# A change to a kernel

A Trainium2 kernel in raw Bass. Each change is traced through the code before it is run; then its result is given, and at the end why.

## The inputs

From the reference program:

~~~python
kernel_name = 'mk_adj_preln_d1_adj_r2_b6136f'
_drawn_inputs = setup_inputs
def setup_inputs(seed: int=0):
    np.random.seed(seed)
    _w = jnp.asarray
    def _rec_inputs():
        import jax
        import jax.numpy as jnp
        _gk = jax.random.key(seed)
        x = 0.0002141 + 1 * jax.random.normal(jax.random.fold_in(_gk, 1), (8192, 64), jnp.float32)
        _w = (1.0 + jnp.arange(8192, dtype=jnp.float32)) ** (-0.5)
        _w = _w / _w.mean()
        _pij = jnp.clip(0.000976562 * _w[:, None] * _w[None, :], 0.0, 1.0)
        _a = jax.random.uniform(jax.random.fold_in(_gk, 2), (8192, 8192)) < _pij
        _a = jnp.logical_or(_a, jnp.eye(8192, dtype=bool))
        _af = _a.astype(jnp.float32)
        _af = _af * jax.random.uniform(jax.random.fold_in(_gk, 3), (8192, 8192), jnp.float32, 0.05, 1)
        adj = _af
        return (x, adj)
    x, adj = _rec_inputs()
    def _L0_gnn_setup():
        import jax, jax.numpy as jnp
        import numpy as np
        N, D = (6144, 64)
        def _ggc(x, adj, W, wih, whh, bih, bhh):
            m = adj @ (x @ W)
            gi = m @ wih.T + bih
            gh = x @ whh.T + bhh
            i_r, i_z, i_n = jnp.split(gi, 3, axis=-1)
            h_r, h_z, h_n = jnp.split(gh, 3, axis=-1)
            r = jax.nn.sigmoid(i_r + h_r)
            z = jax.nn.sigmoid(i_z + h_z)
            n = jnp.tanh(i_n + r * h_n)
            return (1.0 - z) * n + z * x
        key = jax.random.key(seed)
        ks = jax.random.split(key, 8)
        s = 1.0 / np.sqrt(D)
        return {'x': jax.random.normal(ks[0], (N, D), jnp.float32), 'adj': jax.random.uniform(ks[1], (N, N), jnp.float32), 'W1': jax.random.normal(ks[2], (D, D), jnp.float32) * s, 'wih1': jax.random.normal(ks[3], (3 * D, D), jnp.float32) * s, 'whh1': jax.random.normal(ks[4], (3 * D, D), jnp.float32) * s, 'bih1': jnp.zeros((3 * D,), jnp.float32), 'bhh1': jnp.zeros((3 * D,), jnp.float32), 'W2': jax.random.normal(ks[5], (D, D), jnp.float32) * s, 'wih2': jax.random.normal(ks[6], (3 * D, D), jnp.float32) * s, 'whh2': jax.random.normal(ks[7], (3 * D, D), jnp.float32) * s, 'bih2': jnp.zeros((3 * D,), jnp.float32), 'bhh2': jnp.zeros((3 * D,), jnp.float32)}
    _L0_gnn_all = _L0_gnn_setup()
    _L0_gnn_in = {k: v for k, v in _L0_gnn_all.items() if k in ('W1', 'wih1', 'whh1', 'bih1', 'bhh1', 'W2', 'wih2', 'whh2', 'bih2', 'bhh2')}
    del _L0_gnn_all
    return {'x': x, 'adj': adj, 'L0_gnn_W1': _L0_gnn_in['W1'], 'L0_gnn_wih1': _L0_gnn_in['wih1'], 'L0_gnn_whh1': _L0_gnn_in['whh1'], 'L0_gnn_bih1': _L0_gnn_in['bih1'], 'L0_gnn_bhh1': _L0_gnn_in['bhh1'], 'L0_gnn_W2': _L0_gnn_in['W2'], 'L0_gnn_wih2': _L0_gnn_in['wih2'], 'L0_gnn_whh2': _L0_gnn_in['whh2'], 'L0_gnn_bih2': _L0_gnn_in['bih2'], 'L0_gnn_bhh2': _L0_gnn_in['bhh2']}
def setup_inputs(seed=0):
    import zlib
    import numpy as np
    out = dict(_drawn_inputs(seed))
    spreads = {'L0_gnn_bih1': (0.0, 0.328),
     'L0_gnn_bhh1': (0.0, 0.573),
     'L0_gnn_bih2': (0.0, 0.33),
     'L0_gnn_bhh2': (0.0, 0.543)}
    factors = {}
    for name, (base, spread) in spreads.items():
        noise = np.random.default_rng([zlib.crc32(name.encode()), seed]).standard_normal(out[name].shape)
        drawn = base * np.exp(spread * noise) if base else spread * noise
        out[name] = jnp.asarray(drawn.astype(out[name].dtype))
    for name, factor in factors.items():
        out[name] = (out[name] * factor).astype(out[name].dtype)
    return out
~~~

## The kernel

This version passes the check below.

~~~python
import concourse.bass as bass
from concourse import mybir
from contextlib import ExitStack
def adjacency_gru_two_layers(nc: bass.Bass, adj: bass.AP, x: bass.AP, x_feat: bass.AP, consts: bass.AP, out: bass.AP):
    fp32 = mybir.dt.float32
    ALU, ACT, AX = mybir.AluOpType, mybir.ActivationFunctionType, mybir.AxisListType
    N, D = 8192, 64
    P = 128
    BLK = 512
    HB = BLK // 2
    NB = N // BLK
    C = BLK // P
    RING = 7
    HOLD = 3
    EPS = 1e-5
    Y2, Y1 = slice(0, D), slice(D, 2 * D)
    LO, HI = slice(0, D), slice(D, 2 * D)
    WR, WZ, WN = ([slice(192 * l + 64 * g, 192 * l + 64 * (g + 1)) for l in range(2)] for g in range(3))
    WALL = [slice(0, 192), slice(192, 384)]
    WT = [slice(384, 448), slice(448, 512)]
    WIH = [slice(512, 704), slice(704, 896)]
    IDENT = slice(896, 1024)
    BIH, BHH = slice(1024, 1030), slice(1030, 1036)
    COLS = 1036
    PIECES = [(3, 4), (4, 6), (6, 9), (9, 13), (13, 16), (0, 3)]
    ORDER = [b for piece in PIECES for b in range(*piece)]
    def ahead(t):
        return list(range(t + HOLD, NB)) if t < NB else []
    def held(t):
        return list(range(t, min(t + HOLD, NB)))
    def due(t):
        return [i for i in range(t - 1, t - 1 - HOLD, -1) if i >= 0]
    later = [(i, j) for j in range(HOLD, NB - 2) for i in range(j - HOLD + 1)]
    AGAIN = []
    at = 0
    for t in range(NB + 1):
        n = [0, 0, 0, 0, 0, 1, 2, 3, 4, 5, 6, 7, 8, 9, 7, 8, 6][t]
        AGAIN.append(later[at:at + n])
        at += n
    assert at == len(later)
    LAST = [(15, []), (6, [14]), (7, [14]), (14, []), (8, [14]), (9, [14]), (13, []), (0, [14]), (10, [14]), (12, []),
            (1, [14]), (11, [14]), (2, [14]), (3, [14]), (4, [14]), (5, [14])]
    GATES_AFTER = [[]] * 2 + [[k] for k in range(NB - 5)] + [[NB - 5, NB - 4], [NB - 3], [NB - 2]]
    CATS = 3
    LEAD = 2
    GATES_AT, TURN_AT, DUE_AT = 2, 5, 6
    number = {}
    group = {}
    passing = {}
    def count_tile(layer, i, j, through_ring):
        number[layer, i, j] = len(number) + 1
        if through_ring:
            passing[layer, i, j] = len(passing)
    FORE_AT = [[] for t in range(NB + 1)]
    FORE_AT[1] = [(6, (15, 0)), (7, (14, 0)), (10, (13, 0)), (11, (12, 0)), (14, (11, 0))]
    FORE_AT[2] = [(6, (15, 1)), (7, (14, 1)), (10, (13, 1)), (11, (12, 1))]
    FORE_AT[3] = [(6, (15, 2)), (7, (14, 2)), (10, (13, 2))]
    EARLY = [tile for places in FORE_AT for place, tile in places]
    FORE_ROWS = sorted({tile[0] for tile in EARLY})
    TURN = []
    for t in range(NB + 1):
        single = [("one", t, j) for j in ahead(t)] + [("two", i, j) for i, j in AGAIN[t]]
        double = [("both", t, j) for j in range(t if t < NB else 0) if (t, j) not in EARLY]
        cut = len(single)
        order, free = single[:cut], single[cut:]
        for k, tile in enumerate(double):
            upto = len(free) if k + 1 == len(double) else round((k + 0.5) * len(free) / len(double))
            taken = len(order) - cut - k
            order += free[taken:upto] + [tile]
        if not double:
            order += free
        TURN.append(order)
        for place, tile in FORE_AT[t]:
            TURN[t].insert(place, ("fore",) + tile)
    for t in range(NB + 1):
        for n, (kind, i, j) in enumerate(TURN[t]):
            if n == DUE_AT and t < NB:
                for r in due(t):
                    group[r, t - 1] = len(group)
                    count_tile(2, r, t - 1, False)
            if kind in ("two", "fore"):
                group[i, j] = len(group)
            count_tile(2 if kind == "two" else 1, i, j, True)
        if t < NB:
            for j in held(t):
                count_tile(1, t, j, False)
    for row, before in LAST:
        cols = before + [NB - 1]
        group[row, cols[0]] = len(group)
        for j in cols:
            count_tile(2, row, j, row <= NB - 1 - HOLD or j < NB - 1)
    freed_by = [number[tile] for tile in passing]
    doubles = [(i, j) for t in range(NB) for kind, i, j in TURN[t] if kind == "both"]
    double_at = {tile: m for m, tile in enumerate(doubles)}
    def fores_before(t):
        return max([group[tile] + 1 for tile in EARLY if tile[0] == t], default=0)
    def hold_slot(i, j):
        k = j - i
        return k * (k + 1) // 2 + i % (k + 1)
    ctx = ExitStack()
    with ctx:
        def sb(name, shape, dt=fp32):
            return ctx.enter_context(nc.sbuf_tensor(name, shape, dt))
        def pb(name, shape):
            return ctx.enter_context(nc.psum_tensor(name, shape, fp32))
        def sem(name):
            return ctx.enter_context(nc.semaphore(name))
        y = sb("y", [P, NB, C, 2 * D])
        acc2 = sb("acc2", [P, NB, BLK])
        hs = sb("hs", [P, NB, HB])
        ring = sb("ring", [P, RING, C, BLK])
        hold = sb("hold", [P, HOLD * (HOLD + 1) // 2, C, BLK])
        cst = sb("cst", [P, COLS])
        sums = sb("sums", [P, 2, 3, 2, HB])
        terms = sb("terms", [P, 2, 4, 2, D])
        joint = sb("joint", [P, HB])
        shared = sb("shared", [P, HB])
        left_m = sb("left_m", [P, BLK])
        cat_pair = sb("cat_pair", [P, 2, BLK])
        m_up = sb("m_up", [P, BLK])
        rz_first = sb("rz_first", [P, 2, HB])
        n_first = sb("n_first", [P, HB])
        mix_first = sb("mix_first", [P, HB])
        ln_stat = sb("ln_stat", [P, 3, NB * C])
        eps = sb("eps", [P, 1])
        up = [pb(f"up{k}", [P, BLK]) for k in range(2)]
        low = [pb(f"low{k}", [P, BLK]) for k in range(2)]
        late = [pb(f"late{k}", [P, BLK]) for k in range(2)]
        hr = [pb("hr_ps", [P, BLK]), up[0]]
        iz = [pb("iz_ps", [P, BLK]), up[1]]
        N_PART, S_PART = slice(0, HB), slice(HB, BLK)
        t_ps = hr[0][:, S_PART]
        rz = [rz_first, sums[:, 0, 0]]
        n_gate = [n_first[:, :], sums[:, 0, 1, 0]]
        mix = [mix_first[:, :], sums[:, 0, 1, 1]]
        cat = [cat_pair[:, 0], cat_pair[:, 1], sums[:, 1, 0].rearrange("p c n -> p (c n)")]
        def gate_set(q):
            return q % 2 if q >= NB else 0
        def cat_of(q):
            return cat[q % 2 if q < NB else (q - NB) % CATS]
        def cat_freed(q):
            return q - 1 if q < NB + 2 else NB if q == NB + 2 else q - CATS + 1
        def quarters(tile):
            return tile[:, 0:2, 0:HB], tile[:, 2:4, 0:HB], tile[:, 0:2, HB:BLK], tile[:, 2:4, HB:BLK]
        x_tok = hs.rearrange("p b (c d) -> p (b c) d", d=D)
        squares = [acc2[:, 8 + 4 * k:10 + 4 * k, :].rearrange("p b (c d) -> p (b c) d", d=D) for k in range(2)]
        resid_slots = (HOLD * (HOLD + 1) // 2 - 1, HOLD * (HOLD - 1) // 2)
        resid = [hold[:, s].rearrange("p c (k n) -> p (c k) n", n=HB) for s in resid_slots]
        consts_in = sem("consts_in")
        x_in = [sem(f"x_in{k}") for k in range(len(PIECES))]
        ring_in = [sem(f"ring_in{k}") for k in range(RING)]
        hold_in = [sem(f"hold_in{k}") for k in range(HOLD * (HOLD + 1) // 2)]
        resid_in = [sem(f"resid_in{k}") for k in range(2)]
        out_written = sem("out_written")
        eps_set = sem("eps_set")
        x_centred = sem("x_centred")
        x_squared = sem("x_squared")
        squares_summed = sem("squares_summed")
        std_ready = sem("std_ready")
        h0_ready = sem("h0_ready")
        h0_flat = sem("h0_flat")
        h0_turned = sem("h0_turned")
        h0_kept = sem("h0_kept")
        w_multiplied = sem("w_multiplied")
        w_kept = sem("w_kept")
        bias_ready = sem("bias_ready")
        tile_done = sem("tile_done")
        terms_ready = sem("terms_ready")
        s1_ready = sem("s1_ready")
        s4_ready = sem("s4_ready")
        right_moved = sem("right_moved")
        shared_ready = sem("shared_ready")
        shared_moved = sem("shared_moved")
        low_kept = sem("low_kept")
        zeroed = sem("zeroed")
        up_moved = sem("up_moved")
        cat_lo = sem("cat_lo")
        cat_hi = sem("cat_hi")
        cat_m = sem("cat_m")
        n_done = sem("n_done")
        r_ready = sem("r_ready")
        z_ready = sem("z_ready")
        n_pre_ready = sem("n_pre_ready")
        n_ready = sem("n_ready")
        z_applied = sem("z_applied")
        mix_ready = sem("mix_ready")
        h1_turned = sem("h1_turned")
        h1_kept = sem("h1_kept")
        hs_kept = sem("hs_kept")
        late_added = sem("late_added")
        out_ready = sem("out_ready")
        dve_step = sem("dve_step")
        pool_step = sem("pool_step")
        block = ctx.enter_context(nc.Block())
        @block.sync
        def _(sp):
            def load_passing(layer, i, j):
                n = passing[layer, i, j]
                if n >= RING:
                    sp.wait_ge(tile_done, freed_by[n - RING])
                sp.dma_start(ring[:, n % RING], adj[i, j]).then_inc(ring_in[n % RING], 16)
            def load_x(k):
                b0, b1 = PIECES[k]
                sp.dma_start(x_tok[:, b0 * C:b1 * C, :], x[:, b0 * C:b1 * C, :]).then_inc(x_in[k], 16)
            load_x(0)
            for t in range(NB):
                for n, (kind, i, j) in enumerate(TURN[t]):
                    load_passing(2 if kind == "two" else 1, i, j)
                    if t == 0 and n + 1 < len(PIECES):
                        load_x(n + 1)
                    if t == 0 and n == 0:
                        sp.dma_start(cst[:, :], consts).then_inc(consts_in, 16)
                for j in held(t):
                    s = hold_slot(t, j)
                    before = t - (j - t + 1)
                    if before >= 0:
                        sp.wait_ge(tile_done, number[2, before, t - 1])
                    sp.dma_start(hold[:, s], adj[t, j]).then_inc(hold_in[s], 16)
            for kind, i, j in TURN[NB]:
                load_passing(2, i, j)
            for k, row in enumerate((NB - HOLD - 2, NB - HOLD - 1)):
                sp.wait_ge(tile_done, number[2, row, row + HOLD - 1])
                sp.dma_start(resid[k], x_feat[:, 8 * k:8 * k + 8, :]).then_inc(resid_in[k], 16)
            for row, before in LAST:
                for j in before + [NB - 1]:
                    if (2, row, j) in passing:
                        load_passing(2, row, j)
            for k, (row, before) in enumerate(LAST):
                sp.wait_ge(out_ready, k + 1)
                sp.dma_start(out[:, row, :], resid[row // 8][:, row % 8, :]).then_inc(out_written, 16)
            sp.wait_ge(out_written, 16 * NB)
        @block.gpsimd
        def _(pool):
            class Chain:
                n = 0
            def count(ins):
                Chain.n += 1
                ins.then_inc(pool_step, 1)
                return Chain.n
            def cat_state(q, row):
                if q >= 2:
                    pool.wait_ge(n_done, cat_freed(q))
                pool.tensor_copy(cat_of(q)[LO, 0:HB], hs[LO, row, :]).then_inc(cat_lo, 1)
            def column_terms(t, j):
                m = double_at[t, j]
                t1, t2, t3, t4 = (terms[:, m % 2, k] for k in range(4))
                b11, b12, b21, b22 = y[:, j, 0:2, Y2], y[:, j, 0:2, Y1], y[:, j, 2:4, Y2], y[:, j, 2:4, Y1]
                pool.wait_ge(h1_kept, j + 1)
                if m >= 2:
                    pool.wait_ge(tile_done, number[(1,) + doubles[m - 2]])
                at = count(pool.tensor_tensor(t1, b12, b11, ALU.subtract))
                pool.tensor_tensor(t3, b22, b12, ALU.subtract)
                pool.wait_ge(pool_step, at)
                at = count(pool.tensor_tensor(t2, b22, t1, ALU.subtract))
                pool.wait_ge(pool_step, at)
                pool.tensor_tensor(t4, t2, b21, ALU.subtract).then_inc(terms_ready, 1)
            def keep_state(t):
                pool.wait_ge(mix_ready, t + 1)
                pool.tensor_scalar(hs[:, t, :], mix[0], 0.0, None, ALU.max).then_inc(hs_kept, 1)
            pool.memset(eps[:, :], EPS).then_inc(eps_set, 1)
            pool.memset(acc2[:, 0, :], 0.0).then_inc(zeroed, 1)
            for k, (b0, b1) in enumerate(PIECES):
                pool.wait_ge(h0_ready, k + 1)
                pool.tensor_copy(x_tok[:, b0 * C:b1 * C, :], y[:, b0:b1, :, Y1].rearrange("p b c d -> p (b c) d"))\
                    .then_inc(h0_flat, 1)
            for t in FORE_ROWS:
                pool.memset(acc2[:, t, :], 0.0).then_inc(zeroed, 1)
            pool.wait_ge(h0_kept, NB)
            for t in range(NB):
                if t >= 1:
                    keep_state(t - 1)
                for kind, i, j in TURN[t]:
                    if kind == "both":
                        column_terms(i, j)
                cat_state(t, t)
            keep_state(NB - 1)
            pool.wait_ge(hs_kept, NB)
            for k, (row, before) in enumerate(LAST):
                cat_state(NB + k, row)
        @block.tensor
        def _(pe):
            def halves(acc, st, cols, tile, first=False):
                for c in range(C):
                    half = (LO, HI)[c % 2]
                    last = pe.matmul(acc[half, :], st[:, c, cols], tile[:, c, :], start=first and c < 2, stop=True,
                                     skip_group_check=True)
                return last
            def tile_of(layer, i, j):
                if (layer, i, j) in passing:
                    n = passing[layer, i, j]
                    pe.wait_ge(ring_in[n % RING], 16 * (n // RING + 1))
                    return ring[:, n % RING]
                s = hold_slot(i, j)
                pe.wait_ge(hold_in[s], 16 * (i // (j - i + 1) + 1))
                return hold[:, s]
            def ahead_product(t, j, first):
                tile = tile_of(1, t, j)
                halves(up[t % 2], y[:, j], Y1, tile, first=first).then_inc(tile_done, 1)
            def both_product(t, j):
                opens = (t, j - 1) in EARLY or j == 0
                m = double_at[t, j]
                if t >= 2 and opens:
                    pe.wait_ge(low_kept, t - 1)
                a11, a12, s1, a22 = quarters(tile_of(1, t, j))
                s3, s2, s4 = (sums[:, m % 2, k] for k in range(3))
                t1, t2, t3, t4 = (terms[:, m % 2, k] for k in range(4))
                b11, b21, b22 = y[:, j, 0:2, Y2], y[:, j, 2:4, Y2], y[:, j, 2:4, Y1]
                def product(bank, half, part, st, moving, first=False):
                    return pe.matmul(low[bank][half, part], st, moving, start=first, stop=True, skip_group_check=True)
                for u in range(2):
                    product(0, LO, N_PART, b11[:, u], a11[:, u], opens and u == 0)
                    product(0, HI, N_PART, b21[:, u], a12[:, u], opens and u == 0)
                pe.wait_ge(terms_ready, m + 1)
                product(1, LO, S_PART, t4[:, 0], a22[:, 0], opens)
                product(1, HI, S_PART, t4[:, 1], a22[:, 1], opens)
                pe.wait_ge(s1_ready, m + 1)
                for u in range(2):
                    product(1, LO, N_PART, t1[:, u], s1[:, u])
                    product(0, HI, S_PART, t3[:, u], s3[:, u])
                pe.wait_ge(s4_ready, m + 1)
                for u in range(2):
                    product(0, LO, S_PART, t2[:, u], s2[:, u])
                    last = product(1, HI, N_PART, b22[:, u], s4[:, u])
                last.then_inc(tile_done, 1)
            def fore_product(i, j):
                g = group[i, j]
                pe.wait_ge(late_added, g - 1)
                tile = tile_of(1, i, j)
                for c in range(C):
                    last = pe.matmul(late[g % 2][:, :], y[:, j, c, :], tile[:, c, :], start=c == 0, stop=True,
                                     skip_group_check=True)
                last.then_inc(tile_done, 1)
            def late_products(row, cols):
                g = group[row, cols[0]]
                if g >= 2:
                    pe.wait_ge(late_added, g - 1)
                for j in cols:
                    tile = tile_of(2, row, j) if j - row >= HOLD else hold[:, hold_slot(row, j)]
                    halves(late[g % 2], y[:, j], Y2, tile, first=j == cols[0]).then_inc(tile_done, 1)
            def gate_products(layer, q):
                pe.wait_ge(cat_lo, q + 1)
                pe.wait_ge(cat_hi, q + 1)
                pe.wait_ge(cat_m, q + 1)
                before = q - 1 if q > NB else q
                if before >= 1:
                    pe.wait_ge(z_ready, before)
                    pe.wait_ge(n_pre_ready, before)
                src, k = cat_of(q), gate_set(q)
                for bank, w in ((hr[k], WR), (iz[k], WZ)):
                    for h, half in enumerate((LO, HI)):
                        pe.matmul(bank[half, S_PART], cst[:, w[layer]], src[:, h * HB:(h + 1) * HB], start=True,
                                  stop=True, skip_group_check=True)
                for h, half in enumerate((LO, HI)):
                    pe.matmul(hr[k][half, N_PART], cst[LO, WN[layer]], src[LO, h * HB:(h + 1) * HB], start=True,
                              stop=True, skip_group_check=True)
                    last = pe.matmul(iz[k][half, N_PART], cst[HI, WN[layer]], src[HI, h * HB:(h + 1) * HB], start=True,
                                     stop=True, skip_group_check=True)
                last.then_inc(n_done, 1)
            def turn_h0(i):
                b = ORDER[i]
                pe.wait_ge(h0_flat, 1 + [b0 <= b < b1 for b0, b1 in PIECES].index(True))
                if i >= 1:
                    pe.wait_ge(h0_kept, i)
                for k in range(2):
                    last = pe.transpose(t_ps[:, k * P:(k + 1) * P], hs[:, b, k * P:(k + 1) * P], cst[:, IDENT])
                last.then_inc(h0_turned, 1)
            def turn_h1(t):
                pe.wait_ge(mix_ready, t + 1)
                for k in range(2):
                    last = pe.transpose(t_ps[:, k * P:(k + 1) * P], mix[0][:, k * P:(k + 1) * P], cst[:, IDENT])
                last.then_inc(h1_turned, 1)
            def combine_weights():
                pe.wait_ge(consts_in, 16)
                for layer in range(2):
                    pe.matmul(iz[0][HI, WALL[layer]], cst[LO, WT[layer]], cst[LO, WIH[layer]], start=True, stop=True)\
                        .then_inc(w_multiplied, 1)
            def due_products(t):
                pe.wait_ge(h1_kept, t)
                for i in due(t):
                    late_products(i, [t - 1])
            def step_of_chain(n, t):
                if t >= 1 and n == GATES_AT:
                    if t == 1:
                        pe.wait_ge(h0_kept, NB)
                        pe.wait_ge(w_kept, 1)
                    gate_products(0, t - 1)
                if t >= 1 and n == TURN_AT:
                    turn_h1(t - 1)
            for t in range(NB):
                for n, (kind, i, j) in enumerate(TURN[t]):
                    step_of_chain(n, t)
                    if t >= 1 and n == DUE_AT:
                        due_products(t)
                    if kind == "one":
                        if t == 0:
                            pe.wait_ge(h0_ready, 1 + [b0 <= j < b1 for b0, b1 in PIECES].index(True))
                        ahead_product(t, j, n == 0)
                        if t == 0:
                            if n == 0:
                                combine_weights()
                                pe.wait_ge(w_kept, 1)
                            turn_h0(n)
                    elif kind == "two":
                        late_products(i, [j])
                    elif kind == "fore":
                        fore_product(i, j)
                    else:
                        both_product(t, j)
                for n, j in enumerate(held(t)):
                    if t == 0:
                        pe.wait_ge(h0_ready, len(PIECES))
                    ahead_product(t, j, n == 0 and not ahead(t))
                    if t == 0:
                        turn_h0(len(ahead(0)) + n)
            for n, (kind, i, j) in enumerate(TURN[NB]):
                step_of_chain(n, NB)
                late_products(i, [j])
            pe.wait_ge(h1_kept, NB)
            for k, (row, before) in enumerate(LAST):
                late_products(row, before + [NB - 1])
                for g in GATES_AFTER[k]:
                    gate_products(1, NB + g)
            gate_products(1, 2 * NB - 1)
        @block.scalar
        def _(act):
            def keep_h0(i):
                act.wait_ge(h0_turned, i + 1)
                act.activation(hs[:, ORDER[i], :], t_ps, ACT.Copy).then_inc(h0_kept, 1)
            def cat_state(q, row):
                if q >= 2:
                    act.wait_ge(n_done, cat_freed(q))
                act.activation(cat_of(q)[LO, HB:BLK], hs[HI, row, :], ACT.Copy).then_inc(cat_hi, 1)
            def sigmoids(layer, q):
                k = gate_set(q)
                before = q - 1 if q > NB else q
                act.wait_ge(n_done, q + 1)
                if before >= 1:
                    act.wait_ge(n_pre_ready, before)
                col = BIH.start + 3 * layer
                act.activation(rz[k][:, 0, :], hr[k][:, S_PART], ACT.Sigmoid, bias=cst[:, col:col + 1]).then_inc(r_ready, 1)
                if before >= 1:
                    act.wait_ge(z_applied, before)
                act.activation(rz[k][:, 1, :], iz[k][:, S_PART], ACT.Sigmoid, bias=cst[:, col + 1:col + 2])\
                    .then_inc(z_ready, 1)
            def tanh(layer, q):
                act.wait_ge(n_pre_ready, q + 1)
                col, gate = BIH.start + 3 * layer + 2, n_gate[gate_set(q)]
                act.activation(gate, gate, ACT.Tanh, bias=cst[:, col:col + 1]).then_inc(n_ready, 1)
            def move_joint(t):
                act.wait_ge(tile_done, number[1, t, t - 1])
                if t >= 2:
                    act.wait_ge(low_kept, t - 1)
                act.activation(joint[:, :], low[0][:, S_PART], ACT.Copy).then_inc(right_moved, 1)
                act.wait_ge(shared_ready, t)
                act.activation(shared[HI, :], shared[LO, :], ACT.Copy).then_inc(shared_moved, 1)
            act.wait_ge(eps_set, 1)
            kept = 0
            for k, (b0, b1) in enumerate(PIECES + [PIECES[-1]]):
                if k < len(PIECES):
                    part, sq = slice(b0 * C, b1 * C), squares[k % 2]
                    act.wait_ge(x_centred, k + 1)
                    act.activation(sq[:, 0:(b1 - b0) * C, :], x_tok[:, part, :], ACT.Square).then_inc(x_squared, 1)
                    act.wait_ge(squares_summed, k + 1)
                    act.activation(ln_stat[:, 2, part], ln_stat[:, 2, part], ACT.Sqrt, bias=eps[:, :], scale=1.0 / D)\
                        .then_inc(std_ready, 1)
                if k == 1:
                    act.wait_ge(w_multiplied, 2)
                    act.activation(cst[HI, 0:384], iz[0][HI, 0:384], ACT.Copy).then_inc(w_kept, 1)
                if k >= 1:
                    for _ in range(*PIECES[k - 1]):
                        keep_h0(kept)
                        kept += 1
            act.wait_ge(h0_kept, NB)
            act.wait_ge(bias_ready, 1)
            for t in range(NB):
                cat_state(t, t)
                if t >= 1:
                    move_joint(t)
                act.wait_ge(tile_done, number[1, t, held(t)[-1]])
                if t >= 1:
                    act.wait_ge(cat_m, t)
                act.activation(m_up[HI, :], up[t % 2][LO, :], ACT.Copy).then_inc(up_moved, 1)
                sigmoids(0, t)
                tanh(0, t)
                act.wait_ge(h1_turned, t + 1)
                act.activation(y[:, t, :, Y2], t_ps.rearrange("p (c d) -> p c d", d=D), ACT.Relu)\
                    .then_inc(h1_kept, 1)
            act.wait_ge(hs_kept, NB)
            for k, (row, before) in enumerate(LAST):
                cat_state(NB + k, row)
                act.wait_ge(late_added, group[row, (before + [NB - 1])[0]] + 1)
                act.wait_ge(cat_m, NB + k)
                act.activation(m_up[HI, :], acc2[LO, row, :], ACT.Copy).then_inc(up_moved, 1)
                for g in GATES_AFTER[k]:
                    sigmoids(1, NB + g)
                    tanh(1, NB + g)
            sigmoids(1, 2 * NB - 1)
            tanh(1, 2 * NB - 1)
        @block.vector
        def _(dve):
            class Chain:
                n = 0
            def count(ins):
                Chain.n += 1
                ins.then_inc(dve_step, 1)
                return Chain.n
            def step(ins):
                dve.wait_ge(dve_step, count(ins))
            def add_late(row, cols):
                g = group[row, cols[0]]
                dve.wait_ge(tile_done, number[2 if cols[0] >= row else 1, row, cols[-1]])
                if cols[0] < row:
                    dve.wait_ge(zeroed, 1 + len(FORE_ROWS))
                elif row == 0:
                    dve.wait_ge(zeroed, 1)
                else:
                    dve.wait_ge(low_kept, row)
                if g >= 1:
                    dve.wait_ge(late_added, g)
                dve.tensor_tensor(acc2[:, row, :], late[g % 2][:, :], acc2[:, row, :], ALU.add).then_inc(late_added, 1)
            def block_sums(t, j):
                m, n = double_at[t, j], passing[1, t, j]
                a11, a12, a21, a22 = quarters(ring[:, n % RING])
                s3, s2, s4 = (sums[:, m % 2, k] for k in range(3))
                dve.wait_ge(ring_in[n % RING], 16 * (n // RING + 1))
                if m >= 2:
                    dve.wait_ge(tile_done, number[(1,) + doubles[m - 2]])
                at = count(dve.tensor_tensor(s3, a11, a21, ALU.subtract))
                dve.tensor_tensor(a21, a21, a22, ALU.add).then_inc(s1_ready, 1)
                dve.wait_ge(dve_step, at)
                step(dve.tensor_tensor(s2, a22, s3, ALU.subtract))
                dve.tensor_tensor(s4, a12, s2, ALU.subtract).then_inc(s4_ready, 1)
            def join_low(t):
                fore = t in FORE_ROWS
                part2 = acc2[:, t, :]
                dve.wait_ge(tile_done, number[1, t, t - 1])
                dve.wait_ge(right_moved, t)
                step(dve.tensor_tensor(joint[LO, :], low[0][LO, N_PART], joint[LO, :], ALU.add))
                dve.tensor_tensor(shared[LO, :], low[1][LO, N_PART], joint[LO, :], ALU.add).then_inc(shared_ready, 1)
                if not fore:
                    dve.tensor_tensor(part2[:, S_PART], joint[:, :], low[1][:, S_PART], ALU.subtract)
                    dve.tensor_copy(part2[:, N_PART], low[0][:, N_PART])
                dve.wait_ge(shared_moved, t)
                dve.tensor_tensor(left_m[HI, N_PART], low[1][HI, N_PART], shared[HI, :], ALU.add)
                ins = dve.tensor_tensor(left_m[HI, S_PART], joint[HI, :], shared[HI, :], ALU.add)
                if not fore:
                    ins.then_inc(low_kept, 1)
                else:
                    step(ins)
                    dve.wait_ge(late_added, fores_before(t))
                    step(dve.tensor_tensor(left_m[HI, :], left_m[HI, :], part2[HI, :], ALU.add))
                    step(dve.tensor_tensor(joint[:, :], joint[:, :], low[1][:, S_PART], ALU.subtract))
                    dve.tensor_tensor(part2[LO, S_PART], part2[LO, S_PART], joint[LO, :], ALU.add)
                    dve.tensor_copy(part2[HI, S_PART], joint[HI, :])
                    dve.tensor_copy(part2[HI, N_PART], low[0][HI, N_PART])
                    dve.tensor_tensor(part2[LO, N_PART], low[0][LO, N_PART], part2[LO, N_PART], ALU.add)                        .then_inc(low_kept, 1)
            def messages(t):
                dst = cat_of(t)[HI, :]
                dve.wait_ge(tile_done, number[1, t, held(t)[-1]])
                if t >= 2:
                    dve.wait_ge(n_done, cat_freed(t))
                if t >= 1:
                    dve.wait_ge(low_kept, t)
                    step(dve.tensor_tensor(dst, up[t % 2][HI, :], left_m[HI, :], ALU.add))
                    dve.wait_ge(up_moved, t + 1)
                    dve.tensor_tensor(dst, dst, m_up[HI, :], ALU.add).then_inc(cat_m, 1)
                else:
                    dve.wait_ge(up_moved, 1)
                    dve.tensor_tensor(dst, up[0][HI, :], m_up[HI, :], ALU.add).then_inc(cat_m, 1)
            def candidate(layer, q):
                k = gate_set(q)
                col, dst = BHH.start + 3 * layer + 2, n_gate[k]
                dve.wait_ge(n_done, q + 1)
                dve.wait_ge(r_ready, q + 1)
                step(dve.scalar_tensor_tensor(out=dst, in0=hr[k][:, N_PART], scalar=cst[:, col:col + 1],
                                              in1=rz[k][:, 0, :], op0=ALU.add, op1=ALU.mult))
                dve.wait_ge(z_ready, q + 1)
                dve.tensor_tensor(dst, iz[k][:, N_PART], dst, ALU.add).then_inc(n_pre_ready, 1)
            def blend(q, row):
                k = gate_set(q)
                dve.wait_ge(n_ready, q + 1)
                dve.wait_ge(z_ready, q + 1)
                step(dve.tensor_tensor(mix[k], hs[:, row, :], n_gate[k], ALU.subtract))
                dve.tensor_tensor(mix[k], mix[k], rz[k][:, 1, :], ALU.mult).then_inc(z_applied, 1)
                dve.wait_ge(z_applied, q + 1)
            for k, (b0, b1) in enumerate(PIECES):
                n, rows = (b1 - b0) * C, slice(b0 * C, b1 * C)
                part = x_tok[:, rows, :]
                mean, rstd, var = (ln_stat[:, r, rows] for r in range(3))
                dve.wait_ge(x_in[k], 16)
                step(dve.tensor_reduce(mean, part, AX.X, ALU.add))
                step(dve.tensor_scalar(mean, mean, 1.0 / D, None, ALU.mult))
                dve.tensor_tensor(part, part, mean.unsqueeze(2).to_broadcast([P, n, D]), ALU.subtract)\
                    .then_inc(x_centred, 1)
                dve.wait_ge(x_squared, k + 1)
                dve.tensor_reduce(var, squares[k % 2][:, 0:n, :], AX.X, ALU.add).then_inc(squares_summed, 1)
                dve.wait_ge(std_ready, k + 1)
                step(dve.reciprocal(rstd, var))
                h0 = y[:, b0:b1, :, Y1].rearrange("p b c d -> p (b c) d")
                dve.scalar_tensor_tensor(out=h0, in0=part, scalar=0.0, in1=rstd.unsqueeze(2).to_broadcast([P, n, D]),
                                         op0=ALU.max, op1=ALU.mult).then_inc(h0_ready, 1)
            dve.wait_ge(consts_in, 16)
            for layer in range(2):
                at_ih, at_hh = BIH.start + 3 * layer, BHH.start + 3 * layer
                ins = dve.tensor_tensor(cst[:, at_ih:at_ih + 2], cst[:, at_ih:at_ih + 2], cst[:, at_hh:at_hh + 2], ALU.add)
            ins.then_inc(bias_ready, 1)
            def first_layer(n, t):
                if t >= 1 and n == GATES_AT:
                    candidate(0, t - 1)
                if t >= 1 and n == GATES_AT + 1:
                    if t >= 2:
                        dve.wait_ge(h1_turned, t - 1)
                        dve.wait_ge(hs_kept, t - 1)
                    blend(t - 1, t - 1)
                    dve.tensor_tensor(mix[0], mix[0], n_gate[0], ALU.add).then_inc(mix_ready, 1)
            for t in range(NB + 1):
                if t >= 1:
                    messages(t - 1)
                for n, (kind, i, j) in enumerate(TURN[t]):
                    first_layer(n, t)
                    if n == DUE_AT and t < NB:
                        for r in due(t):
                            add_late(r, [t - 1])
                    for kind2, i2, j2 in TURN[t][n + LEAD:n + LEAD + 1]:
                        if kind2 == "both":
                            block_sums(i2, j2)
                    if kind in ("two", "fore"):
                        add_late(i, [j])
                if 1 <= t < NB:
                    join_low(t)
            def second_layer_out(q, row):
                k = gate_set(q)
                res = resid[row // 8][:, row % 8, :]
                step(dve.tensor_tensor(mix[k], mix[k], n_gate[k], ALU.add))
                dve.wait_ge(resid_in[row // 8], 16)
                dve.scalar_tensor_tensor(out=res, in0=mix[k], scalar=0.0, in1=res, op0=ALU.max, op1=ALU.add)\
                    .then_inc(out_ready, 1)
            dve.wait_ge(hs_kept, NB)
            dve.wait_ge(h1_turned, NB)
            for k, (row, before) in enumerate(LAST):
                q, behind = NB + k, GATES_AFTER[k - 1] if k else []
                add_late(row, before + [NB - 1])
                for g in behind:
                    blend(NB + g, LAST[g][0])
                dve.wait_ge(n_done, cat_freed(q))
                dve.wait_ge(up_moved, q + 1)
                dve.tensor_tensor(cat_of(q)[HI, :], acc2[HI, row, :], m_up[HI, :], ALU.add).then_inc(cat_m, 1)
                if k < NB - 1:
                    for g in behind:
                        second_layer_out(NB + g, LAST[g][0])
                for g in GATES_AFTER[k]:
                    candidate(1, NB + g)
            second_layer_out(2 * NB - 3, LAST[NB - 3][0])
            candidate(1, 2 * NB - 1)
            for q in (2 * NB - 2, 2 * NB - 1):
                blend(q, LAST[q - NB][0])
                second_layer_out(q, LAST[q - NB][0])
def kernel(**inputs):
    import numpy as np
    import concourse.bacc as bacc
    from concourse.bass_utils import run_bass_kernel_spmd
    N, D, P, BLK = 8192, 64, 128, 512
    NB, C = N // BLK, BLK // P
    a = {k: np.asarray(v) for k, v in inputs.items()}
    adj = a["adj"].reshape(NB, BLK, NB, 2, 2, P)
    adj_tiles = np.empty((NB, NB, P, C, BLK), adj.dtype)
    for i in range(NB):
        adj_tiles[i] = adj[i].transpose(1, 4, 3, 2, 0).reshape(NB, P, C, BLK)
    x_tok = np.ascontiguousarray(a["x"].reshape(NB, 2, 2, P, D).transpose(3, 0, 2, 1, 4)).reshape(P, NB * C, D)
    x_feat = np.ascontiguousarray(a["x"].reshape(NB, 2, BLK // 2, D).transpose(1, 3, 0, 2)).reshape(P, NB, BLK // 2)
    consts = np.zeros((P, 1036), np.float32)
    for layer in range(2):
        name = "L0_gnn_%s" + str(layer + 1)
        consts[0:D, 192 * layer:192 * (layer + 1)] = a[name % "whh"].T
        consts[0:D, 384 + 64 * layer:448 + 64 * layer] = a[name % "W"].T
        consts[0:D, 512 + 192 * layer:704 + 192 * layer] = a[name % "wih"].T
        for half in range(2):
            consts[D * half:D * (half + 1), 1024 + 3 * layer:1027 + 3 * layer] = a[name % "bih"].reshape(3, D).T
            consts[D * half:D * (half + 1), 1030 + 3 * layer:1033 + 3 * layer] = a[name % "bhh"].reshape(3, D).T
    consts[:, 896:1024] = np.eye(P, dtype=np.float32)
    nc = bacc.Bacc("TRN2", target_bir_lowering=False, num_devices=1, dynamic_dma_scratch_size=1024)
    arrays = {"adj_tiles": adj_tiles, "x_tok": x_tok, "x_feat": x_feat, "consts": consts}
    args = [nc.dram_tensor(k, v.shape, mybir.dt.from_np(v.dtype), kind="ExternalInput").ap() for k, v in arrays.items()]
    args.append(nc.dram_tensor("out_feat", (P, NB, BLK // 2), mybir.dt.float32, kind="ExternalOutput").ap())
    adjacency_gru_two_layers(nc, *args)
    got = run_bass_kernel_spmd(nc, [arrays], core_ids=[0]).results[0]["out_feat"]
    return np.ascontiguousarray(got.reshape(2, D, NB, BLK // 2).transpose(2, 0, 3, 1)).reshape(N, D)
~~~

## The check

Each version is built for the chip and then run in the instruction-level simulator with its race detector on. The run must end, and the outputs must be finite and agree with the reference within bounds. A version can fail by a data race, a semaphore race, a deadlock, NaN or inf, wrong values, a read of memory that it has not written, or a refusal by the build. The simulator fills memory that was never written with NaN and refuses most reads of bytes that still belong to an earlier tile. The race detector takes semaphore waits and drains, with what follows from them, as order. Queue order serves between TensorE's matmuls and transposes, except in the row-tile case below; on another engine it does not order a compute instruction's write after an earlier compute instruction's read, whatever the distance. It also counts as data races, when nothing orders them, two engines on one PSUM bank and 32-partition quadrant, reads included; two matmuls from different row tiles of one tiling mode into one bank and quadrant; and two Pool instructions in which different Q7 cores both read or both write the same 16 partitions, the cores being counted from each operand's start partition. A wait on an engine's compute instruction covers its earlier compute instructions. Most reads of SBUF or PSUM bytes last written under another tensor's name are refused, padding included.

## Change 1, to the kernel above

~~~diff
--- before.py
+++ after.py
@@ -210,12 +210,6 @@
                         load_x(n + 1)
                     if t == 0 and n == 0:
                         sp.dma_start(cst[:, :], consts).then_inc(consts_in, 16)
-                for j in held(t):
-                    s = hold_slot(t, j)
-                    before = t - (j - t + 1)
-                    if before >= 0:
-                        sp.wait_ge(tile_done, number[2, before, t - 1])
-                    sp.dma_start(hold[:, s], adj[t, j]).then_inc(hold_in[s], 16)
             for kind, i, j in TURN[NB]:
                 load_passing(2, i, j)
             for k, row in enumerate((NB - HOLD - 2, NB - HOLD - 1)):
@@ -453,6 +447,13 @@
                 act.activation(joint[:, :], low[0][:, S_PART], ACT.Copy).then_inc(right_moved, 1)
                 act.wait_ge(shared_ready, t)
                 act.activation(shared[HI, :], shared[LO, :], ACT.Copy).then_inc(shared_moved, 1)
+            def load_held(t):
+                for j in held(t):
+                    s = hold_slot(t, j)
+                    before = t - (j - t + 1)
+                    if before >= 0:
+                        act.wait_ge(tile_done, number[2, before, t - 1])
+                    act.dma_start(hold[:, s], adj[t, j]).then_inc(hold_in[s], 16)
             act.wait_ge(eps_set, 1)
             kept = 0
             for k, (b0, b1) in enumerate(PIECES + [PIECES[-1]]):
@@ -473,6 +474,7 @@
             act.wait_ge(h0_kept, NB)
             act.wait_ge(bias_ready, 1)
             for t in range(NB):
+                load_held(t)
                 cat_state(t, t)
                 if t >= 1:
                     move_joint(t)
~~~

### Trace

1. The diff, hunk by hunk.
 - Hunk 1 removes from SP's turn loop the three loads per turn into `hold[:, s]`, with their `tile_done` waits and their `hold_in[s]` increments.
 - Hunk 2 defines `load_held(t)` on ACT: same slots, same waits through `act.wait_ge`, same source `adj[t, j]`, same increment of 16.
 - Hunk 3 calls `load_held(t)` first in ACT's `for t in range(NB)`, after `act.wait_ge(h0_kept, NB)` and `act.wait_ge(bias_ready, 1)`.

2. Is the DMA legal on ACT? The Trainium skill's DMA page lists both SP and ACT as HWDGE issuers. This is a plain fp32 copy from DRAM to SBUF with 128 partitions outermost, no cast and no transpose. The operands are those SP had, and no buffer grows. That point closes.

3. Slots and counts. `hold_slot` with k = j - i gives slot 0 for k=0, slots 1 and 2 for k=1, and slots 3, 4, 5 for k=2. For t=0 the tiles (0,0), (0,1), (0,2) go to slots 0, 1, 3. PE waits `16 * (i // (j - i + 1) + 1)`, so (0,0) needs `hold_in[0]` ≥ 16. For t=1, (1,1) returns to slot 0 and needs 32. The load order per slot has not changed, so the values match.

4. A middle trip, t=5. `before` is 4, 3, 2 for j = 5, 6, 7, so ACT waits for `number[2, 4, 4]`, `number[2, 3, 4]`, `number[2, 2, 4]`. Those are the products of `due(5)`, issued by PE at place 6 of turn 5. Could PE be held short of place 6 by something ACT does later in trip 5? PE needs `cat_hi` 5, `h1_kept` 5 and, through DVE, `up_moved` 5, `r_ready` 5 and `z_ready` 5. All come from ACT trips up to t=4. `low_kept` 4 needs `move_joint(4)`, also earlier. Pool's `column_terms` and SP's ring loads do not wait on ACT's trip 5. The wait can be met.

5. The last trip, t=15: `held(15)` is [15], `before` = 14, and ACT waits for `number[2, 14, 14]`, in `due(15)`. PE needs `h1_kept` 15 for it, posted by ACT trip 14. That also proceeds. The waits for reuse in the steady state close.

6. The first trip, t=0. `before` is -1, -2, -3, so there is no `tile_done` wait. The remaining question is what stands in front of `load_held(0)` on ACT. The prologue runs `keep_h0(kept)` for all 16 blocks and then `act.wait_ge(h0_kept, NB)`. `keep_h0(i)` begins `act.wait_ge(h0_turned, i + 1)`.

7. Who posts `h0_turned`? Only PE's `turn_h0`. `ahead(0)` is 3..15, 13 tiles. `AGAIN[0]` is empty, there are no doubles and `FORE_AT[0]` is empty, so TURN[0] has 13 entries and calls `turn_h0(0)` to `turn_h0(12)`. That brings `h0_turned` to 13. The other three come from the held loop: `turn_h0(len(ahead(0)) + n)`, each after `ahead_product(t, j, ...)`.

8. PE's first held product is (0,0). `count_tile(1, t, j, False)` keeps it out of `passing`, so `tile_of` reaches `pe.wait_ge(hold_in[s], ...)` with slot 0 and value 16. Does anything else increment `hold_in[0]`? The SP lines are gone, and the `resid` loads post to `resid_in`. The only source is `act.dma_start(...)` in `load_held`.

9. Following ACT to that point: `PIECES` sizes are 1, 2, 3, 4, 3, 3. In the last prologue trip (`PIECES + [PIECES[-1]]`), `kept` must run through 13, 14, 15. `keep_h0(12)` passes at `h0_turned` 13. `keep_h0(13)` waits for 14, which needs `turn_h0(13)`, which stands behind PE's wait on `hold_in[0]` ≥ 16, which needs `load_held(0)`, which stands behind `keep_h0(13)` on ACT. The cycle is closed. In the version before, SP issued these loads without any wait on ACT's prologue.

10. Can another queue break it? SP runs ahead into turn 1 until a ring slot is held back by `tile_done`. Pool waits at `h0_kept` 16. DVE finishes the LayerNorm, sets `bias_ready`, then waits in `messages(0)` for `number[1, 0, 2]`. None of them posts `h0_turned` or `hold_in`.

11. Could a race be met before the stop? Up to there the only executed accesses are those of the passing prologue, PE's part of turn 0 before the held tiles, and ring loads; no `hold` DMA starts. SP's ring loads still carry their `freed_by` waits. Nothing new is unordered.

12. Weighing: reuse in the later turns would hold, but the first turn cannot finish on any schedule, since ACT waits for the 14th transpose and PE for a tile that ACT has not loaded. The forecast is a deadlock in turn 0, with `h0_turned` at 13 and `hold_in[0]` at 0.

Verdict before the run: it deadlocks (chance of passing: 2 in 100).

### Result

The version deadlocked.

~~~text
DeadlockException: Deadlock detected!
simulate(): machine quiescent with 36 timeline(s) still parked — deadlock:
  core 0 I-1809: parked on SemWait { wait: SyncWait { sync_type: semaphore, id: 114, ant_name: Some("hold_in0"), wait_mode: sem_ge_imm, wait_value: Some(16), wait_reg: None }, receive_overhead_ns: 29 }
  core 0 I-5761: parked on SemWait { wait: SyncWait { sync_type: semaphore, id: 130, ant_name: Some("h0_turned"), wait_mode: sem_ge_imm, wait_value: Some(14), wait_reg: None }, receive_overhead_ns: 8 }
  core 0 I-6416: parked on SemWait { wait: SyncWait { sync_type: semaphore, id: 135, ant_name: Some("tile_done"), wait_mode: sem_ge_imm, wait_value: Some(16), wait_reg: None }, receive_overhead_ns: 11 }
  core 0 I-715: parked on SemWait { wait: SyncWait { sync_type: semaphore, id: 131, ant_name: Some("h0_kept"), wait_mode: sem_ge_imm, wait_value: Some(16), wait_reg: None }, receive_overhead_ns: 35 }
[cut]
~~~

## Trying a fix

Steps 8 and 9 found it: PE waits for `hold_in0` at 16, ACT in `keep_h0(13)` for `h0_turned` at 14; `tile_done` 16 and `h0_kept` 16 only follow. The message is cut. Turn 0's loads need no wait, so they must be issued before the prologue.

~~~diff
--- before.py
+++ after.py
@@ -455,4 +455,5 @@
                         act.wait_ge(tile_done, number[2, before, t - 1])
                     act.dma_start(hold[:, s], adj[t, j]).then_inc(hold_in[s], 16)
+            load_held(0)
             act.wait_ge(eps_set, 1)
             kept = 0
@@ -475,5 +476,6 @@
             act.wait_ge(bias_ready, 1)
             for t in range(NB):
-                load_held(t)
+                if t >= 1:
+                    load_held(t)
                 cat_state(t, t)
                 if t >= 1:
~~~

`load_held(0)` fills fresh slots 0, 1 and 3 without a wait, so `turn_h0(13)` to `turn_h0(15)` can follow. Each slot's load order and count of 16 stay as they were. Later trips wait only for products of `due(t)`, which need `h1_kept` t, posted one trip earlier. The `resid` loads remain ordered through `hold_in` and `tile_done`. A small risk is a later wait that the stop in turn 0 hid. Chance of passing: 93 in 100.

The patched version passed the check.

The run confirms that the cycle is gone and that the later turns' waits on ACT are met; the patched version was not run on a chip. The patch cures the fault and keeps all held loads on ACT, with no added wait. One word is too strong: "must be issued before the prologue". The cycle needs `load_held(0)` only ahead of `keep_h0(13)`. No other place needs mending.

## Why change 1 failed

The rule comes from the code: each engine reaches its waits in program order, so a load must not stand behind a wait that needs the load's own consumer. Before the change, SP's queue protected turn 0's held loads: ahead of them SP waited only on `tile_done`, up to 6, which needs `h0_kept` at 4 but never the 14th transpose. A chip would hang too (not run); the Trainium skill, "Debugging Trainium Hangs", names unsatisfiable semaphore waits as a cause.

The trace in hindsight. Step 9 decided it, with the count of 13 from step 7 and the sole poster of `hold_in[0]` from step 8. The last sentence of step 9 is false as written: SP names no semaphore of ACT's prologue, but its ring loads before `hold` wait for `tile_done` 6, which stands behind PE's `turn_h0(4)` and so behind `h0_kept` 4. This does not touch the verdict, since those waits are met without any held tile. Step 1's "three loads per turn" is too many for the end: `held(14)` has two tiles and `held(15)` one. The counts of step 7, the sole source in step 8 and the cycle in step 9 hold.

The failing run stopped in turn 0 and reported no race or refusal before that. It does not reach the later turns judged in steps 4 and 5; the patched version, which keeps `load_held(t)` on ACT for `t >= 1`, bears those out. No step rested on left-out lines.

To carry over. When loads move to another engine's queue, list every wait that now stands before each of them, and check whether any of those waits needs a consumer of the same loads, in the prologue as well as in the steady state.
